# A change to a kernel

A Trainium2 kernel in raw Bass. Each change is traced through the code before it is run; then its result is given, and at the end why.

## The reference

~~~python
import numpy as np
import jax
import jax.numpy as jnp
def _softmax(x, axis=-1):
    return jax.nn.softmax(x, axis=axis)
def _gelu(x):
    return jax.nn.gelu(x, approximate=True)
def _silu(x):
    return jax.nn.silu(x)
def _sigmoid(x):
    return jax.nn.sigmoid(x)
def _layernorm(x, axis=-1, eps=1e-05):
    m = jnp.mean(x, axis=axis, keepdims=True)
    v = jnp.var(x, axis=axis, keepdims=True)
    return (x - m) / jnp.sqrt(v + eps)
def _scatter_add(tgt, idx, src, axis=0):
    return tgt.at[idx].add(src)
def _segment_sum(src, seg, n):
    return jax.ops.segment_sum(src, seg, n)
kernel_name = 'mk_audio_tower_d1_tok_audfeat1024_r4_b60842'
def setup_inputs(seed: int=0):
    np.random.seed(seed)
    _w = jnp.asarray
    def _rec_inputs():
        import jax
        import jax.numpy as jnp
        _rk = jax.random.key(seed)
        x = -0.000105767 + 0.999885 * jax.random.normal(jax.random.fold_in(_rk, 1), (32, 256, 256), jnp.float32)
        return x
    x = _rec_inputs()
    def _L0_tok_setup():
        import jax, jax.numpy as jnp
        import numpy as np
        B, NP1, D = (64, 577, 256)
        key = jax.random.key(seed)
        k1, k2, k3 = jax.random.split(key, 3)
        X = jax.random.normal(k1, (B, NP1, D), dtype=jnp.float32)
        W = jax.random.normal(k2, (2 * D, D), dtype=jnp.float32) * (1.0 / np.sqrt(2 * D))
        b = jax.random.normal(k3, (D,), dtype=jnp.float32) * 0.01
        return {'X': X, 'W': W, 'b': b}
    _L0_tok_all = _L0_tok_setup()
    _L0_tok_in = {k: v for k, v in _L0_tok_all.items() if k in ('W', 'b')}
    del _L0_tok_all
    def _L0_attn_setup():
        import jax, jax.numpy as jnp
        import numpy as np
        import math
        NUM_BUCKETS = 32
        MAX_DISTANCE = 128
        N_HEAD = 16
        HEAD_DIM = 64
        HIDDEN = 256
        def _rel_buckets(S):
            half = NUM_BUCKETS // 2
            max_exact = half // 2
            coeff = (half - max_exact) / math.log(MAX_DISTANCE / max_exact)
            pos = jnp.arange(S, dtype=jnp.int32)
            rel = pos[None, :] - pos[:, None]
            arel = jnp.abs(rel)
            base = jnp.where(rel > 0, half, 0)
            distant = max_exact + (jnp.log(jnp.maximum(arel, 1).astype(jnp.float32) / max_exact) * coeff).astype(jnp.int32)
            distant = jnp.minimum(distant, half - 1)
            return base + jnp.where(arel < max_exact, arel, distant)
        key = jax.random.key(seed)
        k1, k2, k3, k4 = jax.random.split(key, 4)
        B, S = (2, 512)
        std = 1.0 / math.sqrt(HIDDEN)
        x = jax.random.normal(k1, (B, S, HIDDEN), dtype=jnp.float32)
        emb_weight = jax.random.normal(k2, (NUM_BUCKETS, N_HEAD), dtype=jnp.float32) * 0.5
        qkv_w = jax.random.normal(k3, (3 * N_HEAD * HEAD_DIM, HIDDEN), dtype=jnp.float32) * std
        o_w = jax.random.normal(k4, (HIDDEN, N_HEAD * HEAD_DIM), dtype=jnp.float32) * std
        return {'x': x, 'emb_weight': emb_weight, 'qkv_w': qkv_w, 'o_w': o_w}
    _L0_attn_all = _L0_attn_setup()
    _L0_attn_in = {k: v for k, v in _L0_attn_all.items() if k in ('emb_weight', 'qkv_w', 'o_w')}
    del _L0_attn_all
    def _L0_ffn_setup():
        import jax, jax.numpy as jnp
        import numpy as np
        DIM = 256
        HIDDEN = 768
        SCALE = 1.0 / 127.0
        def _dequant(w_int, dtype):
            return w_int.astype(dtype) * jnp.asarray(SCALE, dtype)
        key = jax.random.key(seed)
        k_x, k_g, k_u, k_d = jax.random.split(key, 4)
        x = jax.random.normal(k_x, (4, 512, DIM), dtype=jnp.float32)
        w_gate = jax.random.randint(k_g, (HIDDEN, DIM), -127, 128, dtype=jnp.int32)
        w_up = jax.random.randint(k_u, (HIDDEN, DIM), -127, 128, dtype=jnp.int32)
        w_down = jax.random.randint(k_d, (DIM, HIDDEN), -127, 128, dtype=jnp.int32)
        return {'x': x, 'w_gate': w_gate, 'w_up': w_up, 'w_down': w_down}
    _L0_ffn_all = _L0_ffn_setup()
    _L0_ffn_in = {k: v for k, v in _L0_ffn_all.items() if k in ('w_gate', 'w_up', 'w_down')}
    del _L0_ffn_all
    return {'x': x, 'L0_tok_W': _L0_tok_in['W'], 'L0_tok_b': _L0_tok_in['b'], 'L0_attn_emb_weight': _L0_attn_in['emb_weight'], 'L0_attn_qkv_w': _L0_attn_in['qkv_w'], 'L0_attn_o_w': _L0_attn_in['o_w'], 'L0_ffn_w_gate': _L0_ffn_in['w_gate'], 'L0_ffn_w_up': _L0_ffn_in['w_up'], 'L0_ffn_w_down': _L0_ffn_in['w_down']}
def reference(x, L0_tok_W, L0_tok_b, L0_attn_emb_weight, L0_attn_qkv_w, L0_attn_o_w, L0_ffn_w_gate, L0_ffn_w_up, L0_ffn_w_down):
    import jax
    import jax.numpy as jnp
    def _L0_tok_ref(X, W, b):
        import jax, jax.numpy as jnp
        import numpy as np
        B, NP1, D = (64, 577, 256)
        readout = X[:, :1, :]
        other = X[:, 1:, :]
        d = other.shape[-1]
        W1, W2 = (W[:d], W[d:])
        proj = jnp.einsum('bpd,de->bpe', other, W1) + jnp.einsum('bod,de->boe', readout, W2) + b
        return jax.nn.gelu(proj, approximate=False)
    def _L0_attn_ref(x, emb_weight, qkv_w, o_w):
        import jax, jax.numpy as jnp
        import numpy as np
        import math
        NUM_BUCKETS = 32
        MAX_DISTANCE = 128
        N_HEAD = 16
        HEAD_DIM = 64
        HIDDEN = 256
        def _rel_buckets(S):
            half = NUM_BUCKETS // 2
            max_exact = half // 2
            coeff = (half - max_exact) / math.log(MAX_DISTANCE / max_exact)
            pos = jnp.arange(S, dtype=jnp.int32)
            rel = pos[None, :] - pos[:, None]
            arel = jnp.abs(rel)
            base = jnp.where(rel > 0, half, 0)
            distant = max_exact + (jnp.log(jnp.maximum(arel, 1).astype(jnp.float32) / max_exact) * coeff).astype(jnp.int32)
            distant = jnp.minimum(distant, half - 1)
            return base + jnp.where(arel < max_exact, arel, distant)
        B, S, D = x.shape
        qkv = x @ qkv_w.T
        qkv = qkv.reshape(B, S, 3, N_HEAD, HEAD_DIM)
        q = qkv[:, :, 0].transpose(0, 2, 1, 3)
        k = qkv[:, :, 1].transpose(0, 2, 1, 3)
        v = qkv[:, :, 2].transpose(0, 2, 1, 3)
        bias = emb_weight[_rel_buckets(S)]
        bias = bias.transpose(2, 0, 1)[None]
        scale = HEAD_DIM ** (-0.5)
        scores = jnp.einsum('bhqd,bhkd->bhqk', q, k) * scale + bias
        attn = jax.nn.softmax(scores, axis=-1)
        a = jnp.einsum('bhqk,bhkd->bhqd', attn, v)
        a = a.transpose(0, 2, 1, 3).reshape(B, S, N_HEAD * HEAD_DIM)
        return a @ o_w.T
    def _L0_ffn_ref(x, w_gate, w_up, w_down):
        import jax, jax.numpy as jnp
        import numpy as np
        DIM = 256
        HIDDEN = 768
        SCALE = 1.0 / 127.0
        def _dequant(w_int, dtype):
            return w_int.astype(dtype) * jnp.asarray(SCALE, dtype)
        wg = _dequant(w_gate, x.dtype)
        wu = _dequant(w_up, x.dtype)
        wd = _dequant(w_down, x.dtype)
        gate = jnp.einsum('bsd,hd->bsh', x, wg)
        up = jnp.einsum('bsd,hd->bsh', x, wu)
        h = jax.nn.silu(gate) * up
        return jnp.einsum('bsh,dh->bsd', h, wd)
    h = _L0_tok_ref(x, L0_tok_W, L0_tok_b)
    h = h + _L0_attn_ref(_layernorm(h, axis=-1), L0_attn_emb_weight, L0_attn_qkv_w, L0_attn_o_w)
    h = h + _L0_ffn_ref(_layernorm(h, axis=-1), L0_ffn_w_gate, L0_ffn_w_up, L0_ffn_w_down)
    return h
_drawn_inputs = setup_inputs
def setup_inputs(seed=0):
    import zlib
    import numpy as np
    out = dict(_drawn_inputs(seed))
    spreads = {}
    factors = {}
    for name, (base, spread) in spreads.items():
        noise = np.random.default_rng([zlib.crc32(name.encode()), seed]).standard_normal(out[name].shape)
        drawn = base * np.exp(spread * noise) if base else spread * noise
        out[name] = jnp.asarray(drawn.astype(out[name].dtype))
    for name, factor in factors.items():
        out[name] = (out[name] * factor).astype(out[name].dtype)
    return out
~~~

## The kernel

This version passes the check below. Parts that the changes do not touch are left out, as marked.

~~~python
import math
from contextlib import ExitStack
from functools import partial
import numpy as np
import concourse.bass as bass
from concourse import mybir
F32 = mybir.dt.float32
F32R = mybir.dt.float32r
I32 = mybir.dt.int32
ALU = mybir.AluOpType
ACT = mybir.ActivationFunctionType
P = 128
B, T, D = 32, 256, 256
S = T - 1
EVEN = S // 16 * 16
SLOTS = 4
H, DH = 16, 64
PAIRS = H // 2
INNER = H * DH
F = 768
KD = D // P
MT = F // P
TT = T // P
BUCKETS, MAX_DISTANCE = 32, 128
EPS = 1e-5
W_SCALE = 1.0 / 127.0
Q_SCALE = DH ** -0.5
HIGHEST = 3.0e38
REL = 2 * T - 1
WINDOW = T + P
PARTS = ((0, 0), (0, 1), (1, 0))
LHS_HI_ONLY = ((0, 0), (0, 1))
RHS_HI_ONLY = ((0, 0), (1, 0))
# ... lines 34 to 43 left out
def count(per_batch, batch, k=0):
    return batch * per_batch + (k + 1)
def tower_kernel(nc, x_cols, readout, tok_w, tok_b, emb, one_hot, w_qk, w_v, w_o, w_gate, w_up,
                 w_down, out):
    r_dram = nc.dram_tensor("readout_rows", [B, D], F32, kind="Internal").ap()
    rel_dram = nc.dram_tensor("bias_rows", [H, REL + 1], F32, kind="Internal").ap()
    ctx = ExitStack()
    with ctx:
        def sb(name, shape, dt=F32, where=ctx):
            return where.enter_context(nc.sbuf_tensor(name, shape, dt))
        def sem(name):
            return ctx.enter_context(nc.semaphore(name))
# ... lines 56 to 65 left out
        ps = ctx.enter_context(nc.psum_tensor("ps", [P, 8, 512], F32))
# ... lines 67 to 85 left out
        NST, CH = 5, 512
        GATED = 2
# ... lines 88 to 108 left out
        V_GROUP = ((1, 0), (0, 0), (0, 1), (1, 1))
        GU_BANK = (7, 3, 7, 7, 3, 7)
        LAST_GU_BANK = (1, 2, 4, 5, 3, 0)
        pieces = []
        def piece(src, dst, is_int, scale, k, ks, n, w):
            src3 = src.rearrange("(k p) n -> p k n", p=P)
            pieces.append((src3[:, k:k + ks, n:n + w], dst[:, 0, k:k + ks, n:n + w],
                           dst[:, 1, k:k + ks, n:n + w], is_int, ks, w, scale))
        def rows(src, dst, is_int, scale, columns, w=CH):
            for n in columns:
                for k in range(KD):
                    piece(src, dst, is_int, scale, k, 1, n, w)
        rows(w_qk, wqk, False, -Q_SCALE, (0,))
        rows(w_qk, wqk, False, 1.0, (INNER,))
        rows(w_v, wv, False, 1.0, (0,))
        rows(w_qk, wqk, False, -Q_SCALE, (CH,))
        rows(w_qk, wqk, False, 1.0, (INNER + CH,))
        rows(w_v, wv, False, 1.0, (CH,))
        for k in range(0, PAIRS, 2):
            piece(w_o, wo, False, 1.0, k, 2, 0, D)
        for src, dst in ((w_gate, wg), (w_up, wu)):
            rows(src, dst, True, 1.0, (0,))
            rows(src, dst, True, 1.0, (CH,), F - CH)
        for k in range(0, MT, 2):
            piece(w_down, wd, True, 1.0, k, 2, 0, D)
        QK_FIRST, V_FIRST, QK_ALL, V_ALL = 4, 6, 10, 12
        integer_pieces = [n for n, p in enumerate(pieces) if p[3]]
        POOL_PIECES = (13, 14, 15)
        FIRST_INT = min(integer_pieces)
        def dve_count(n):
            return n + 1 - sum(k <= n for k in POOL_PIECES)
        def pool_count(n):
            return sum(k <= n for k in POOL_PIECES)
        PIECES_AT = {0: (6, 7, 8), 1: (9, 10), 2: (11, 12), 3: (13,), 4: (14, 15, 16), 5: (17, 18),
                     6: (19, 20), 7: (21, 22, 23), 8: (24, 25), 9: (26,)}
        def stage(n):
            _, _, _, is_int, ks, w, _ = pieces[n]
            s = staged[:, n % NST, 0:ks * w].rearrange("p (k n) -> p k n", k=ks)
            return s.bitcast(I32) if is_int else s
        w1_in = sem("w1_in")
        w1_hi, w1_lo = sem("w1_hi"), sem("w1_lo")
        x_hi, x_lo = sem("x_hi"), sem("x_lo")
        hot_in = sem("hot_in")
        r_in = sem("r_in")
        piece_in = [sem(f"piece_in{s}") for s in range(NST)]
        piece_hi = sem("piece_hi")
        int_hi = sem("int_hi")
        piece_lo = sem("piece_lo")
        wo_piece_lo = sem("wo_piece_lo")
        rel_mm = sem("rel_mm")
        rel_out = sem("rel_out")
        rel_stored = sem("rel_stored")
        r_mm = sem("r_mm")
        r_out = sem("r_out")
        r_stored = sem("r_stored")
        bias_in = [sem(f"bias_in{g}") for g in range(PAIRS)]
        lo_summed = sem("lo_summed")
        table_set = sem("table_set")
        lo_mm = sem("lo_mm")
        lo_reduced = sem("lo_reduced")
        x_in = [sem(f"x_in{s}") for s in range(SLOTS)]
# ... lines 170 to 192 left out
        prob_done = sem("prob_done")
        pT_mm, pT_hi, pT_lo = sem("pT_mm"), sem("pT_hi"), sem("pT_lo")
        av_mm, o_moved, o_added = sem("av_mm"), sem("o_moved"), sem("o_added")
        o_hi, o_lo = sem("o_hi"), sem("o_lo")
# ... lines 197 to 205 left out
        def token_tile(batch):
            return xt[:, batch % SLOTS].rearrange("p k n -> p (k n)").rearrange("p (t n) -> p t n", t=TT)
        def pair(G):
            return divmod(G, PAIRS) if 0 <= G < B * PAIRS else None
        def columns(batch):
            return xt[:, batch % SLOTS].rearrange("p k n -> p (k n)")
        def columns_split(part):
            return hnT[:, part].rearrange("p k n -> p (k n)")
        def readout_tile(batch):
            return heads[:] if batch == 1 else r_rows
        def tok_bank(batch):
            return {0: bank_f, 1: bank_a}.get(batch, bank_s[0])
        def ln_bank(n, batch):
            return bank_f if n == 1 or batch == 1 else bank_t[1]
        def gated_tile(batch, m):
            return prob[:, m // 4, m // 2 % 2, m % 2, :] if batch == B - 1 else gated[:, m % GATED, :]
        def v_bank(n, batch):
            return bank_s[0] if n in (0, 3) and batch > 0 else bank_f
        def gu_bank(batch, m):
            return LAST_GU_BANK[m] if batch == B - 1 else GU_BANK[m]
        def down_bank(batch):
            return bank_f if batch == B - 1 else bank_s[0]
        def transposed(a, half):
            return pT[:, :, a].rearrange("p h k (t s q) -> p h (k t) s q", t=TT, s=2)[:, :, :, half, :]
        def transposed_in(half):
            return ps[:, bank_t[half], :].rearrange("p (h k q) -> p h k q", h=2, q=DH)
        BRANCH_AT = PAIRS + 5
        def run(step, start=0, end=B * PAIRS + 4):
            for G in range(start, end):
                i, g = divmod(G, PAIRS)
                step(G, i, g, 1 <= i < B, i < B - 1)
        with nc.Block() as block:
            @block.sync
            def _(sp):
                def load_x(batch):
                    sp.dma_start(xt[:, batch % SLOTS], x_cols[batch]).then_inc(x_in[batch % SLOTS], 16)
                def load_r(batch):
                    sp.wait_ge(lnT_mm[0], count(1, batch - 1))
                    sp.dma_start(r_rows, r_dram[batch:batch + 1, :].broadcast_to([P, D])
                                 ).then_inc(r_rows_in, 16)
                def load_piece(n):
                    if n >= NST:
                        if n - NST in POOL_PIECES:
                            sp.wait_ge(wo_piece_lo, pool_count(n - NST))
                        else:
                            sp.wait_ge(piece_lo, dve_count(n - NST))
                    sp.dma_start(stage(n), pieces[n][0]).then_inc(piece_in[n % NST], 16)
                def load_bias(g):
                    window = bass.AP(tensor=rel_dram.tensor, offset=2 * g * (REL + 1),
                                     ap=[[1, P], [REL + 1, 2], [1, WINDOW]])
                    sp.dma_start(bias[:, 2 * g:2 * g + 2, :], window).then_inc(bias_in[g], 16)
                def store(batch):
                    rows = token_tile(batch)
                    sp.wait_ge(out_done, count(1, batch))
                    sp.dma_start(out[batch, 0:P, :], rows[:, 0, :]).then_inc(out_free, 16)
                    sp.dma_start(out[batch, P:EVEN, :], rows[0:EVEN - P, 1, :]).then_inc(out_free, 16)
                    sp.dma_start(out[batch, EVEN:S, :], rows[EVEN - P:S - P, 1, :]).then_inc(out_free, 16)
                sp.dma_start(rt[:], readout.rearrange("(k p) n -> p k n", p=P)).then_inc(r_in, 16)
                sp.dma_start(w2[:], tok_w[D:2 * D, :].rearrange("(k p) n -> p k n", p=P)).then_inc(r_in, 16)
                load_x(0)
                sp.dma_start(w1_raw, tok_w[0:D, :].rearrange("(k p) n -> p k n", p=P)).then_inc(w1_in, 16)
                for n in range(QK_FIRST):
                    load_piece(n)
                load_x(1)
                load_piece(QK_FIRST)
                load_piece(QK_FIRST + 1)
                sp.wait_ge(rel_stored, 16)
                load_bias(0)
                for n in range(V_FIRST, len(pieces)):
                    load_piece(n)
                    if n == 6:
                        load_bias(1)
                    if n == 9:
                        load_bias(2)
                    if n in (11, 13, 15, 17, 19):
                        load_bias((n - 5) // 2)
                    if n == 20:
                        sp.wait_ge(tok_mm, 2)
                        sp.wait_ge(w1_lo, 1)
                        load_x(2)
                sp.wait_ge(r_stored, 16)
                load_r(2)
                for i in range(1, B + 2):
                    if i == 1:
                        sp.wait_ge(lo_summed, len(integer_pieces))
                        load_x(3)
                    else:
                        store(i - 2)
                        if i + 2 < B:
                            sp.wait_ge(out_free, 48 * (i - 1))
                            load_x(i + 2)
                    if i + 2 < B:
                        load_r(i + 2)
                sp.wait_ge(out_free, 48 * B)
            @block.gpsimd
            def _(pool):
                pool.memset(ones_row[:], 1.0).then_inc(consts, 1)
                pool.memset(ones_col[:], 1.0).then_inc(consts, 1)
                pool.memset(table[:], 1.0).then_inc(consts, 1)
                pool.memset(ident[:], 0.0).then_inc(consts, 1)
                pool.wait_ge(consts, 4)
                pool.affine_select(out=ident[:], in_=ident[:], compare_op=ALU.not_equal, fill=1.0,
                                   base=0, pattern=[[-1, P]], channel_multiplier=1).then_inc(consts, 1)
                pool.memset(minus_half[:], -0.5).then_inc(consts, 1)
                pool.memset(prob[:], 0.0).then_inc(consts, 1)
                pool.wait_ge(consts, 7)
                def piece_low(n):
                    _, hi, lo, _, _, _, _ = pieces[n]
                    pool.wait_ge(piece_hi, n + 1)
                    pool.tensor_tensor(lo, stage(n), hi.bitcast(F32), ALU.subtract).then_inc(wo_piece_lo, 1)
                def layer_rstd(n, batch):
                    pool.wait_ge(ln_var[n], count(1, batch))
                    pool.tensor_scalar(var_eps[:, n, :], mean_var[:, n, :, 1], EPS, None, ALU.add
                                       ).then_inc(ln_eps[n], 1)
                    pool.wait_ge(ln_eps[n], count(1, batch))
                    pool.tensor_tensor(rstd[:, n, :], var_eps[:, n, :], minus_half[:], ALU.pow
                                       ).then_inc(ln_rstd[n], 1)
                def normalise(n, batch):
                    pool.wait_ge(ln_rstd[n], count(1, batch))
                    src = token_tile(batch)
                    for t in range(TT):
                        ins = pool.tensor_scalar(normed[:, t, :], src[:, t, :], mean_var[:, n, t, 0:1],
                                                 rstd[:, n, t:t + 1], ALU.subtract, ALU.mult)
                    ins.then_inc(ln_done[n], 1)
                def normalise_probs(batch, g):
                    for hh in range(2):
                        pool.wait_ge(inv_done, count(H, batch, 2 * g + hh))
                        pr = prob[:, g % 2, hh, :, 0:S]
                        by = inv[:, g % 2, hh].rearrange("p (t a) -> p t a", a=1).broadcast_to([P, TT, S])
                        pool.tensor_tensor(pr, pr, by, ALU.mult).then_inc(prob_done, 1)
                def heads_split(batch, g):
                    pool.wait_ge(o_added, count(PAIRS, batch, g))
                    pool.sem_inc(passed, 1)
                    pool.tensor_copy(oT[:, g % 2, 0, :], heads[:]).then_inc(o_hi, 1)
                    pool.wait_ge(o_hi, count(PAIRS, batch, g))
                    pool.tensor_tensor(oT[:, g % 2, 1, :], heads[:],
                                       oT[:, g % 2, 0, :].bitcast(F32), ALU.subtract).then_inc(o_lo, 1)
                def gated_lo(batch, m):
                    pool.wait_ge(h_hi, count(MT, batch, m))
                    pool.tensor_tensor(hT[:, m, 1, :], gated_tile(batch, m), hT[:, m, 0, :].bitcast(F32),
                                       ALU.subtract).then_inc(h_lo, 1)
                def columns_lo(batch):
                    pool.wait_ge(x_hi, batch - 1)
                    pool.tensor_tensor(columns_split(1), columns(batch), columns_split(0).bitcast(F32),
                                       ALU.subtract).then_inc(x_lo, 1)
                def integer_high(n):
                    pool.wait_ge(piece_in[n % NST], 16 * (n // NST + 1))
                    pool.tensor_copy(pieces[n][1], stage(n)).then_inc(int_hi, 1)
                layer_rstd(0, 0)
                def step(G, i, g, prev, nxt):
                    if g == 4 and prev:
                        normalise(1, i - 1)
                    if pair(G - 3):
                        heads_split(*pair(G - 3))
                    if pair(G - 1):
                        normalise_probs(*pair(G - 1))
                    if g == 2 and nxt:
                        layer_rstd(0, i + 1)
                    if g == 3 and i > 0:
                        layer_rstd(1, i - 1)
                    if g == 4 and nxt:
                        if prev:
                            pool.wait_ge(lnT_mm[1], count(1, i - 1))
                        normalise(0, i + 1)
                    if g == 5 and prev:
                        gated_lo(i - 1, 0)
                        gated_lo(i - 1, 1)
                    if g == 6 and prev:
                        gated_lo(i - 1, 2)
                    if g == 7 and prev:
                        gated_lo(i - 1, 3)
                        gated_lo(i - 1, 4)
                    if g == 0 and i >= 2:
                        gated_lo(i - 2, 5)
                    if g == 0 and prev and nxt:
                        columns_lo(i + 1)
                    for n in PIECES_AT.get(G - 1, ()):
                        if n in POOL_PIECES:
                            piece_low(n)
                    for n in PIECES_AT.get(G, ()):
                        if n >= FIRST_INT:
                            integer_high(n)
                run(step)
                for m in range(MT):
                    gated_lo(B - 1, m)
            @block.tensor
            def _(pe):
                def split_mm(dst, lhs, rhs, ks, start=True, stop=True, skip=False, parts=PARTS):
                    mm = None
                    n, last = 0, len(ks) * len(parts) - 1
                    for k in ks:
                        for a, b in parts:
                            mm = pe.matmul(dst, lhs(a, k), rhs(b, k), start=(start and n == 0),
                                           stop=(stop and n == last), skip_group_check=skip)
                            n += 1
                    return mm
                def first_tokens(batch):
                    pe.wait_ge(x_in[batch % SLOTS], 16 * (batch // SLOTS + 1))
                    for t in range(TT):
                        for k in range(KD):
                            mm = pe.matmul(ps[:, tok_bank(batch), t * D:(t + 1) * D],
                                           xt[:, batch % SLOTS, k, t * P:(t + 1) * P],
                                           w1_raw[:, k, :], start=(k == 0), stop=(k == KD - 1))
                    mm.then_inc(tok_mm, 1)
# ... lines 410 to 418 left out
                def readout_row(batch):
                    dst = ps[:, (bank_s[1], bank_o)[batch], 0:D]
                    for k in range(KD):
                        pe.matmul(dst, rt[:, k, batch:batch + 1].broadcast_to([P, P]), w2[:, k, :],
                                  start=(k == 0), stop=False)
                    pe.matmul(dst, ones_row[:], b_row[:], start=False, stop=True).then_inc(row_mm, 1)
                def keep_busy(n, bank=bank_qk):
                    for _ in range(n):
                        pe.matmul(ps[:, bank, 0:P], ident[:], ident[:], start=True, stop=True)
                def norm_transposed(n, batch):
                    pe.wait_ge(ln_done[n], count(1, batch))
# ... lines 430 to 452 left out
                def scores(batch, g):
                    pe.wait_ge(qk_lo, count(PAIRS, batch, g))
                    if batch * PAIRS + g > 0:
                        pe.wait_ge(biased, count(H, batch, 2 * g - 1))
                    for t in range(TT):
                        for n, (a, b) in enumerate(PARTS):
                            for hh in range(2):
                                r = slice(hh * DH, (hh + 1) * DH)
                                mm = pe.matmul(ps[:, bank_s[hh], t * T:(t + 1) * T],
                                               qk[r, g % 2, a, t * P:(t + 1) * P],
                                               qk[r, g % 2, b, T:2 * T], start=(n == 0), stop=(n == 2))
                    mm.then_inc(s_mm, 1)
                def probs_transposed(batch, g):
                    for hh in range(2):
                        pe.wait_ge(prob_done, count(H, batch, 2 * g + hh))
                        for k in range(TT):
                            for t in range(TT):
                                for half in range(2):
                                    r = slice(half * DH, (half + 1) * DH)
                                    c = ((hh * TT + k) * TT + t) * DH
                                    mm = pe.transpose(ps[:, bank_t[half], c:c + DH],
                                                      prob[r, g % 2, hh, t, k * P:(k + 1) * P], ident[r, r])
                    mm.then_inc(pT_mm, 1)
                def values_probs(batch, g):
                    if g % 4 == 0:
                        pe.wait_ge(v_lo, count(4, batch, g // 4 * 2 + 1))
                    pe.wait_ge(pT_lo, count(H, batch, 2 * g + 1))
                    for hh in range(2):
                        for b in range(2):
                            for k in range(TT):
                                mm = pe.matmul(ps[:, bank_a, hh * T:(hh + 1) * T],
                                               v[:, k, g, hh * P:(hh + 1) * P], pT[:, hh, b, k, :],
                                               start=(b == 0 and k == 0), stop=(b == 1 and k == 1))
                    mm.then_inc(av_mm, 1)
                def project(batch, g):
                    pe.wait_ge(o_lo, count(PAIRS, batch, g))
                    if batch == 0 and g == 0:
                        pe.wait_ge(piece_lo, dve_count(V_ALL))
                    elif batch == 0 and g % 2 == 0:
                        pe.wait_ge(wo_piece_lo, pool_count(V_ALL + g // 2))
                    for t in range(TT):
                        mm = split_mm(ps[:, bank_o, t * D:(t + 1) * D],
                                      lambda a, k: oT[:, g % 2, a, t * P:(t + 1) * P],
                                      lambda b, k: wo[:, b, k, :], [g],
                                      start=(g == 0 and t == 0), stop=(g == PAIRS - 1), skip=True)
                    if g == PAIRS - 1:
                        mm.then_inc(op_mm, 1)
                def gate_up(batch, m, has_lo):
                    if m == 0:
                        pe.wait_ge(lnT_lo[1], count(1, batch))
                    for j, w in enumerate((wg, wu)):
                        mm = split_mm(ps[:, gu_bank(batch, m), j * T:(j + 1) * T],
                                      lambda a, k: w[:, a, k, m * P:(m + 1) * P],
                                      lambda b, k: hnT[:, b, k, :], range(KD),
                                      parts=PARTS if has_lo else LHS_HI_ONLY)
                    mm.then_inc(gu_mm, 1)
                def down(batch, has_lo, tiles=range(MT)):
                    for m in tiles:
                        pe.wait_ge(h_lo, count(MT, batch, m))
                        for t in range(TT):
                            mm = split_mm(ps[:, down_bank(batch), t * D:(t + 1) * D],
                                          lambda a, k: hT[:, k, a, t * P:(t + 1) * P],
                                          lambda b, k: wd[:, b, k, :], [m],
                                          start=(m == 0 and t == 0), stop=(m == MT - 1), skip=True,
                                          parts=PARTS if has_lo else RHS_HI_ONLY)
                    if m == MT - 1:
                        mm.then_inc(dn_mm, 1)
                def low_halves():
                    pe.wait_ge(v_lo, count(4, 1, 2))
                    pe.wait_ge(lo_summed, len(integer_pieces))
                    pe.matmul(ps[0:1, bank_f, 0:len(integer_pieces)], ones_col[:],
                              lo_sums[:, 0:len(integer_pieces)], start=True, stop=True).then_inc(lo_mm, 1)
                def step(has_lo, G, i, g, prev, nxt):
                    def early():
                        if g == 0 and i < B:
# ... lines 528 to 530 left out
                        if g == 1 and i < B:
                            if nxt and i > 0:
                                pe.wait_ge(biased, count(H, i, 0))
                                tokens(i + 1)
# ... lines 535 to 555 left out
                        if g == 5 and prev:
                            pe.wait_ge(pT_lo, count(H, i, 6))
                            gate_up(i - 1, 1, has_lo)
                        if g == 6 and nxt:
                            if i > 0:
                                pe.wait_ge(pT_lo, count(H, i, 8))
                            else:
                                pe.wait_ge(v_lo, count(4, 0, 3))
                            norm_transposed(0, i + 1)
                        if g == 7 and prev:
                            pe.wait_ge(pT_lo, count(H, i, 10))
                            gate_up(i - 1, 4, has_lo)
                    def score_banks_free():
                        if g == 1 and nxt and i > 0:
                            pe.wait_ge(pre_done, count(1, i + 1))
                        if g == 2 and i >= 2:
# ... lines 572 to 576 left out
                    def transpose_banks_free():
# ... lines 578 to 580 left out
                        if g == 5 and prev:
                            pe.wait_ge(gated_done, count(MT, i - 1, 1))
                        if g == 6 and nxt:
                            pe.wait_ge(lnT_lo[0], count(1, i + 1))
                        if g == 7 and prev:
# ... lines 586 to 655 left out
                pe.wait_ge(hot_in, 32)
                pe.matmul(ps[0:H, bank_s[0], 0:REL], emb_sb[:], hot_sb[:], start=True, stop=True
                          ).then_inc(rel_mm, 1)
                readout_row(1)
                first_tokens(1)
                norm_transposed(0, 0)
                for k in range(KD):
                    pe.matmul(ps[0:B, bank_t[0], 0:D], rt[:, k, :], w2[:, k, :], start=(k == 0), stop=False)
                pe.matmul(ps[0:B, bank_t[0], 0:D], ones_row[:, 0:B], b_row[:], start=False, stop=True
                          ).then_inc(r_mm, 1)
                queries_keys(0, 0)
                run(partial(step, True), 0, BRANCH_AT)
                has_lo = pe.value_load(ffn_has_lo[:], min_val=0, max_val=1)
                with pe.If(has_lo == 0):
                    run(partial(step, False), BRANCH_AT)
                    finish(False)
                with pe.Else():
                    run(partial(step, True), BRANCH_AT)
                    finish(True)
            @block.scalar
            def _(act):
                def piece_high(n):
                    _, hi, _, _, _, _, scale = pieces[n]
                    act.wait_ge(piece_in[n % NST], 16 * (n // NST + 1))
                    act.activation(hi, stage(n), ACT.Copy, scale=scale).then_inc(piece_hi, 1)
# ... lines 681 to 689 left out
                def row_copied(batch):
                    act.wait_ge(row_mm, batch + 1)
                    act.activation(readout_tile(batch), ps[:, (bank_s[1], bank_o)[batch], 0:D], ACT.Copy
                                   ).then_inc(row_out, 1)
                def token_weights_hi():
                    act.wait_ge(w1_in, 16)
                    act.activation(w1[:, 0], w1_raw, ACT.Copy).then_inc(w1_hi, 1)
# ... lines 697 to 703 left out
                def gelu(batch):
                    act.wait_ge(pre_done, count(1, batch))
                    act.activation(token_tile(batch), token_tile(batch), ACT.Gelu).then_inc(gelu_done, 1)
                def norm_hi(n, batch):
                    act.wait_ge(lnT_mm[n], count(1, batch))
                    dst = (xnT, hnT)[n]
                    act.activation(dst[:, 0].rearrange("p k n -> p (k n)"), ps[:, ln_bank(n, batch), :], ACT.Copy
                                   ).then_inc(lnT_hi[n], 1)
                def queries_keys_hi(batch, g):
                    act.wait_ge(qk_mm, count(PAIRS, batch, g))
                    act.activation(qk[:, g % 2, 0], ps[:, bank_qk, :], ACT.Copy).then_inc(qk_hi, 1)
                def values_hi(batch, n):
                    t, half = V_GROUP[n]
                    act.wait_ge(v_mm, count(4, batch, n))
                    dst = v[:, t, half * 4:half * 4 + 4, :].rearrange("p g (s d) -> p g s d", d=DH)
                    src = ps[:, v_bank(n, batch), :].rearrange("p (g s d) -> p g s d", s=2, d=DH)
                    act.activation(dst[:, :, 0:4:3, :], src, ACT.Copy).then_inc(v_hi, 1)
                def exps(batch, g, hh):
                    act.wait_ge(biased, count(H, batch, 2 * g + hh))
                    for t in range(TT):
                        pr = prob[:, g % 2, hh, t, 0:S]
                        ex = act.activation(pr, pr, ACT.Exp, bias=neg_top[:, g % 2, hh, t:t + 1],
                                            scale=-1.0, accum_out=total[:, g % 2, hh, t:t + 1])
                    ex.then_inc(exp_done, 1)
                def probs_hi(batch, g):
                    act.wait_ge(pT_mm, count(PAIRS, batch, g))
                    for half in (1, 0):
                        act.activation(transposed(0, half), transposed_in(half), ACT.Copy).then_inc(pT_hi, 1)
                def heads_moved(batch, g):
                    act.wait_ge(av_mm, count(PAIRS, batch, g))
                    act.activation(moved[:], ps[:, bank_a, :], ACT.Copy).then_inc(o_moved, 1)
                def tanh(batch, m):
                    act.wait_ge(gu_mm, count(MT, batch, m))
                    if batch < B - 1 and m >= GATED:
                        act.wait_ge(h_lo, count(MT, batch, m - GATED))
                    act.activation(gated_tile(batch, m), ps[:, gu_bank(batch, m), 0:T], ACT.Tanh, scale=0.5 * W_SCALE
                                   ).then_inc(tanh_done, 1)
                def gated_hi(batch, m):
                    act.wait_ge(gated_done, count(MT, batch, m))
                    act.activation(hT[:, m, 0, :], gated_tile(batch, m), ACT.Copy).then_inc(h_hi, 1)
                def step(G, i, g, prev, nxt):
                    if pair(G - 2):
                        probs_hi(*pair(G - 2))
# ... lines 747 to 752 left out
                    if g == 5 and prev:
                        tanh(i - 1, 0)
                    if g == 0 and prev and nxt:
                        columns_hi(i + 1)
                    if g == 7 and pair(G + 1):
# ... lines 758 to 785 left out
                    if G == 3:
                        token_weights_hi()
                    if g == 1 and nxt and i > 0:
                        gelu(i + 1)
                    if g == 3 and 0 < i < B:
                        values_hi(i, 2)
                    if g == 5 and prev:
                        gated_hi(i - 1, 0)
                    if g == 6 and nxt:
                        norm_hi(0, i + 1)
                    for n in PIECES_AT.get(G - 2, ()):
                        if n >= FIRST_INT:
                            sum_lo(n)
                    for n in PIECES_AT.get(G, ()):
                        if n < FIRST_INT:
                            piece_high(n)
                    if pair(G - 2):
# ... lines 803 to 844 left out
            def _(dve):
                def piece_low(n):
                    _, hi, lo, _, _, _, scale = pieces[n]
                    if n < FIRST_INT:
                        dve.wait_ge(piece_hi, n + 1)
                    else:
                        dve.wait_ge(int_hi, n - FIRST_INT + 1)
                    if scale == 1.0:
                        dve.tensor_tensor(lo, stage(n), hi.bitcast(F32), ALU.subtract).then_inc(piece_lo, 1)
                    else:
                        dve.scalar_tensor_tensor(lo, stage(n), scale, hi.bitcast(F32), ALU.mult,
                                                 ALU.subtract).then_inc(piece_lo, 1)
                def token_weights_lo():
                    dve.wait_ge(w1_hi, 1)
                    dve.tensor_tensor(w1[:, 1], w1_raw, w1[:, 0].bitcast(F32),
                                      ALU.subtract).then_inc(w1_lo, 1)
                def pre_gelu(batch):
# ... lines 862 to 870 left out
                    ins.then_inc(pre_done, 1)
                def layer_sums(n, batch, ready):
                    dve.wait_ge(ready, count(1, batch))
                    for t in range(TT):
                        ins = dve.bn_stats(stats[:, n, t, :], token_tile(batch)[:, t, :])
                    ins.then_inc(ln_stats[n], 1)
                def layer_var(n, batch):
                    dve.wait_ge(ln_stats[n], count(1, batch))
                    dve.sem_inc(passed, 1)
                    for t in range(TT):
                        ins = dve.bn_aggr(mean_var[:, n, t, :], stats[:, n, t, :])
                    ins.then_inc(ln_var[n], 1)
# ... lines 883 to 889 left out
                def norm_lo(n, batch):
                    dst = (xnT, hnT)[n]
                    dve.wait_ge(lnT_hi[n], count(1, batch))
                    dve.tensor_tensor(dst[:, 1].rearrange("p k n -> p (k n)"), ps[:, ln_bank(n, batch), :],
                                      dst[:, 0].rearrange("p k n -> p (k n)").bitcast(F32), ALU.subtract
                                      ).then_inc(lnT_lo[n], 1)
                def queries_keys_lo(batch, g):
                    dve.wait_ge(qk_hi, count(PAIRS, batch, g))
                    dve.tensor_tensor(qk[:, g % 2, 1], ps[:, bank_qk, :], qk[:, g % 2, 0].bitcast(F32),
                                      ALU.subtract).then_inc(qk_lo, 1)
                def values_lo(batch, n):
                    t, half = V_GROUP[n]
                    dve.wait_ge(v_hi, count(4, batch, n))
                    dst = v[:, t, half * 4:half * 4 + 4, :].rearrange("p g (s d) -> p g s d", d=DH)
                    src = ps[:, v_bank(n, batch), :].rearrange("p (g s d) -> p g s d", s=2, d=DH)
                    dve.tensor_tensor(dst[:, :, 1:3, :], src, dst[:, :, 0:4:3, :].bitcast(F32),
                                      ALU.subtract).then_inc(v_lo, 1)
                def falling(h, first):
                    at = bias[:, h, first:first + 1]
                    return bass.AP(tensor=at.tensor, offset=at.offset, ap=[at.ap[0], [-1, S]])
                def add_bias(batch, g, hh):
                    dve.wait_ge(s_mm, count(PAIRS, batch, g))
                    if batch == 0:
                        dve.wait_ge(bias_in[g], 16)
                    dve.sem_inc(passed, 1)
                    for t in range(TT):
                        b0 = (TT - 1 - t) * P
                        ins = dve.tensor_tensor_reduce(
                            prob[:, g % 2, hh, t, 0:S], ps[:, bank_s[hh], t * T:t * T + S],
                            falling(2 * g + hh, WINDOW - 1 - b0), 1.0, HIGHEST, ALU.add, ALU.min,
                            neg_top[:, g % 2, hh, t:t + 1])
                    ins.then_inc(biased, 1)
                def probs_lo(batch, g, half):
                    dve.wait_ge(pT_hi, count(H, batch, 2 * g + 1 - half))
                    dve.tensor_tensor(transposed(1, half), transposed_in(half),
                                      transposed(0, half).bitcast(F32), ALU.subtract).then_inc(pT_lo, 1)
                def inverse(batch, g, hh):
                    dve.wait_ge(exp_done, count(H, batch, 2 * g + hh))
                    dve.reciprocal(inv[:, g % 2, hh], total[:, g % 2, hh]).then_inc(inv_done, 1)
                def heads_added(batch, g):
                    dve.wait_ge(o_moved, count(PAIRS, batch, g))
                    if batch * PAIRS + g > 0:
                        dve.wait_ge(o_lo, batch * PAIRS + g)
                    dve.tensor_tensor(heads[0:DH, :], ps[0:DH, bank_a, 0:T], moved[DH:P, 0:T],
                                      ALU.add)
                    dve.tensor_tensor(heads[DH:P, :], ps[DH:P, bank_a, T:2 * T], moved[0:DH, T:2 * T],
                                      ALU.add).then_inc(o_added, 1)
                def residual(batch):
                    dve.wait_ge(op_mm, count(1, batch))
                    rows = token_tile(batch).rearrange("p t n -> p (t n)")
                    dve.tensor_tensor(rows, ps[:, bank_o, :], rows, ALU.add).then_inc(h1_done, 1)
                def gating(batch, m):
                    dve.wait_ge(tanh_done, count(MT, batch, m))
                    th = gated_tile(batch, m)
                    dve.scalar_tensor_tensor(th, th, 1.0, ps[:, gu_bank(batch, m), 0:T],
                                             ALU.add, ALU.mult).then_inc(gate_done, 1)
                    dve.wait_ge(gate_done, count(MT, batch, m))
                    dve.tensor_tensor(th, th, ps[:, gu_bank(batch, m), T:2 * T], ALU.mult
                                      ).then_inc(gated_done, 1)
                def output(batch):
                    dve.wait_ge(dn_mm, count(1, batch))
                    flat = token_tile(batch).rearrange("p t n -> p (t n)")
                    dve.scalar_tensor_tensor(flat, ps[:, down_bank(batch), :], 0.5 * W_SCALE ** 3, flat,
                                             ALU.mult, ALU.add).then_inc(out_done, 1)
                def step(G, i, g, prev, nxt):
                    if g == 2 and pair(G - 3):
                        heads_added(*pair(G - 3))
                    if i > 0 and g in (5, 7) and pair(G - 2):
                        probs_lo(*pair(G - 2), 1)
                    if pair(G - 1) and G > 1:
                        add_bias(*pair(G - 1), 1)
                    if (i == 0 or g not in (5, 7)) and pair(G - 2):
                        probs_lo(*pair(G - 2), 1)
                    if pair(G - 2):
                        probs_lo(*pair(G - 2), 0)
                    if g == 2 and i < B and i != 1:
                        values_lo(i, 1)
                    if g == 3 and i > 0:
                        residual(i - 1)
                    if pair(G - 1) and G > 1:
                        inverse(*pair(G - 1), 0)
                    if g == 1 and nxt and i > 0:
                        pre_gelu(i + 1)
                    if g == 2 and nxt:
                        layer_sums(0, i + 1, gelu_done)
                    if g == 2 and i >= 2:
                        output(i - 2)
                    if g == 3 and i > 0:
                        layer_sums(1, i - 1, h1_done)
                    if g == 5 and prev:
                        gating(i - 1, 0)
                    if g == 7 and prev:
                        gating(i - 1, 3)
                    if pair(G - 1) and G > 1:
                        inverse(*pair(G - 1), 1)
                    if g == 4 and 0 < i < B:
                        values_lo(i, 3)
                    if G in (4, 5):
                        values_lo(0, G - 2)
                    if g == 4 and prev:
                        norm_lo(1, i - 1)
                    if g == 5 and prev:
                        gating(i - 1, 1)
                    if g == 6 and prev:
                        gating(i - 1, 2)
                    if g == 6 and nxt:
                        norm_lo(0, i + 1)
                    if g == 7 and prev:
                        gating(i - 1, 4)
                    if g == 0 and 0 < i < B:
                        values_lo(i, 0)
                    if g == 0 and i >= 2:
                        gating(i - 2, 5)
                    if G == 0:
                        values_lo(0, 0)
                        add_bias(0, 0, 0)
                    if pair(G + 1):
                        queries_keys_lo(*pair(G + 1))
                    if G == 0:
                        add_bias(0, 0, 1)
                        inverse(0, 0, 0)
                        inverse(0, 0, 1)
                    if g == 1 and i == 1:
                        values_lo(i, 1)
                    if g == 2 and nxt:
                        layer_var(0, i + 1)
                    if g == 3 and i > 0:
                        layer_var(1, i - 1)
                    if g == 3 and i == B:
                        normalise(1, B - 1)
                    if g == 3 and 0 < i < B:
                        values_lo(i, 2)
                    if G == 4:
                        token_weights_lo()
                    for n in PIECES_AT.get(G, ()):
                        if n < FIRST_INT and n not in POOL_PIECES:
                            piece_low(n)
                    for n in PIECES_AT.get(G - 1, ()):
                        if n >= FIRST_INT:
                            piece_low(n)
                    if g != 1 and pair(G - 2):
                        heads_added(*pair(G - 2))
                    if pair(G) and G > 0:
                        add_bias(i, g, 0)
                    if G == PAIRS + 3:
                        any_low_half()
                def any_low_half():
                    dve.wait_ge(lo_mm, 1)
                    dve.tensor_reduce(lo_sum[:], ps[0:1, bank_f, 0:len(integer_pieces)], mybir.AxisListType.X,
                                      ALU.max).then_inc(lo_reduced, 1)
                    dve.wait_ge(lo_reduced, 1)
                    dve.tensor_scalar(ffn_has_lo[:], lo_sum[:], 0.0, None, ALU.is_gt).then_inc(lo_reduced, 1)
                piece_low(0)
                piece_low(1)
                pre_gelu(0)
                dve.wait_ge(rel_mm, 1)
                dve.tensor_scalar(rel_sb, ps[0:H, bank_s[0], 0:REL], -1.0, None, ALU.mult
                                  ).then_inc(rel_out, 1)
                layer_sums(0, 0, gelu_done)
                layer_var(0, 0)
                piece_low(2)
                piece_low(3)
                normalise(0, 0)
                pre_gelu(1)
                norm_lo(0, 0)
                piece_low(4)
                piece_low(5)
                queries_keys_lo(0, 0)
                dve.wait_ge(r_mm, 1)
# ... lines 1059 to 1064 left out
def kernel(x, L0_tok_W, L0_tok_b, L0_attn_emb_weight, L0_attn_qkv_w, L0_attn_o_w, L0_ffn_w_gate,
# ... lines 1066 to 1088 left out
    args = [nc.dram_tensor(name, a.shape, mybir.dt.from_np(a.dtype), kind="ExternalInput").ap()
            for name, a in arrays.items()]
    out = nc.dram_tensor("out", [B, S, D], F32, kind="ExternalOutput").ap()
# ... lines 1092 to 1095 left out
~~~

## The check

Each version is built for the chip and then run in the instruction-level simulator with its race detector on. The run must end, and the outputs must be finite and agree with the reference within bounds. A version can fail by a data race, a semaphore race, a deadlock, NaN or inf, wrong values, a read of memory that it has not written, or a refusal by the build. The simulator fills memory that was never written with NaN and refuses most reads of bytes that still belong to an earlier tile.

## Change 1, to the kernel above

~~~diff
--- before.py
+++ after.py
@@ -139,8 +139,8 @@
             return n + 1 - sum(k <= n for k in POOL_PIECES)
         def pool_count(n):
             return sum(k <= n for k in POOL_PIECES)
-        PIECES_AT = {0: (6, 7, 8), 1: (9, 10), 2: (11, 12), 3: (13,), 4: (14, 15, 16), 5: (17, 18),
-                     6: (19, 20), 7: (21, 22, 23), 8: (24, 25), 9: (26,)}
+        PIECES_AT = {0: (6, 7, 8), 2: (9, 10, 11), 3: (12, 13), 4: (14, 15, 16), 5: (17, 18), 6: (19, 20),
+                     7: (21, 22), 8: (23, 24), 9: (25, 26)}
         def stage(n):
             _, _, _, is_int, ks, w, _ = pieces[n]
             s = staged[:, n % NST, 0:ks * w].rearrange("p (k n) -> p k n", k=ks)
@@ -279,7 +279,7 @@
                         load_bias(2)
                     if n in (11, 13, 15, 17, 19):
                         load_bias((n - 5) // 2)
-                    if n == 20:
+                    if n == 17:
                         sp.wait_ge(tok_mm, 2)
                         sp.wait_ge(w1_lo, 1)
                         load_x(2)
@@ -375,10 +375,10 @@
                     if g == 7 and prev:
                         gated_lo(i - 1, 3)
                         gated_lo(i - 1, 4)
+                    if g == 0 and prev and nxt:
+                        columns_lo(i + 1)
                     if g == 0 and i >= 2:
                         gated_lo(i - 2, 5)
-                    if g == 0 and prev and nxt:
-                        columns_lo(i + 1)
                     for n in PIECES_AT.get(G - 1, ()):
                         if n in POOL_PIECES:
                             piece_low(n)
@@ -476,13 +476,14 @@
                 def values_probs(batch, g):
                     if g % 4 == 0:
                         pe.wait_ge(v_lo, count(4, batch, g // 4 * 2 + 1))
-                    pe.wait_ge(pT_lo, count(H, batch, 2 * g + 1))
-                    for hh in range(2):
-                        for b in range(2):
+                    for b, ready in enumerate((pT_hi, pT_lo)):
+                        pe.wait_ge(ready, count(H, batch, 2 * g + 1))
+                        for hh in range(2):
                             for k in range(TT):
                                 mm = pe.matmul(ps[:, bank_a, hh * T:(hh + 1) * T],
                                                v[:, k, g, hh * P:(hh + 1) * P], pT[:, hh, b, k, :],
-                                               start=(b == 0 and k == 0), stop=(b == 1 and k == 1))
+                                               start=(b == 0 and k == 0 and hh == 0),
+                                               stop=(b == 1 and k == 1), skip_group_check=True)
                     mm.then_inc(av_mm, 1)
                 def project(batch, g):
                     pe.wait_ge(o_lo, count(PAIRS, batch, g))
@@ -954,6 +955,8 @@
                 def step(G, i, g, prev, nxt):
                     if g == 2 and pair(G - 3):
                         heads_added(*pair(G - 3))
+                    if G == 2:
+                        values_lo(0, 1)
                     if i > 0 and g in (5, 7) and pair(G - 2):
                         probs_lo(*pair(G - 2), 1)
                     if pair(G - 1) and G > 1:
@@ -962,7 +965,7 @@
                         probs_lo(*pair(G - 2), 1)
                     if pair(G - 2):
                         probs_lo(*pair(G - 2), 0)
-                    if g == 2 and i < B and i != 1:
+                    if g == 2 and 1 < i < B:
                         values_lo(i, 1)
                     if g == 3 and i > 0:
                         residual(i - 1)
@@ -1021,14 +1024,14 @@
                         values_lo(i, 2)
                     if G == 4:
                         token_weights_lo()
-                    for n in PIECES_AT.get(G, ()):
-                        if n < FIRST_INT and n not in POOL_PIECES:
-                            piece_low(n)
-                    for n in PIECES_AT.get(G - 1, ()):
-                        if n >= FIRST_INT:
-                            piece_low(n)
+                    low = [n for n in PIECES_AT.get(G, ()) if n < FIRST_INT and n not in POOL_PIECES]
+                    low += [n for n in PIECES_AT.get(G - 1, ()) if n >= FIRST_INT]
+                    for n in low[:1]:
+                        piece_low(n)
                     if g != 1 and pair(G - 2):
                         heads_added(*pair(G - 2))
+                    for n in low[1:]:
+                        piece_low(n)
                     if pair(G) and G > 0:
                         add_bias(i, g, 0)
                     if G == PAIRS + 3:
~~~

### Trace

1. The diff, hunk by hunk.
 - `PIECES_AT`: step 1 loses 9 and 10, step 2 has 9, 10, 11, step 3 has 12, 13, and the integer tail shifts.
 - SP: `load_x(2)` moves from after piece 17+3 to after piece 17.
 - Pool: `columns_lo(i+1)` goes before `gated_lo(i-2,5)`; touches `hnT[:,1]`, `x_lo`.
 - PE `values_probs`: loop order becomes b, hh, k. It waits `pT_hi` for b=0 and `pT_lo` for b=1, with one `start` for `bank_a` and `skip_group_check=True`.
 - DVE: `values_lo(0,1)` moves to the front of step 2.
 - DVE: the first low piece stays before `heads_added`, the rest go after it.

2. Piece numbering: QK and V take 0..11, `w_o` takes 12..15, gate/up take 16..23 and down takes 24..26, so `FIRST_INT` is 16. The new table lists 6..26 once each, in order. DVE handles 6,7,8 at step 0, then 9,10,11 at 2, 12 at 3, 16 at 5, 17,18 at 6, 19,20 at 7, 21,22 at 8, 23,24 at 9, 25,26 at 10. Pool handles 13 at 4 and 14,15 at 5. `piece_lo` rises in the order that `dve_count` assumes.

3. Does the five-slot ring stall? Load n waits for the low half of n-5. Piece 11 waits for 6 (step 0), 12 and 13 for 7 and 8 (step 0), 14 to 16 for 9 to 11 (step 2), 17 for 12 (step 3), 18 for 13 (Pool step 4). Piece 22 waits for 17 (step 6), 24 for 19 (step 7), and 26 for 21 (step 8). Each is used at a later step than its release; 26 is used at step 9. The ring closes.

4. Can the moved `load_x(2)` block SP for ever? It waits `tok_mm` 2 and `w1_lo` 1. `token_weights_lo()` is at DVE `G == 4`; it waits `w1_hi`, given at ACT `G == 3`. Pieces up to 17 and `load_bias(6)` are already issued, and piece 18 is first needed at step 5. Neither engine needs a later SP load to get there. The waits that guard the slot are the same two. The tile declarations are left out, so another alias of slot 2 cannot be checked.

5. Integer tail: `sum_lo(26)` stays at ACT step 11, and 25 joins it there. `low_halves` waits `lo_summed` for all 11, so the branch value still sees every low half. Gate and up of batch 0 start around step 12, after piece 23 at DVE step 9.

6. Pool swap. `gated_lo(i-2,5)` waited `h_hi`, which follows `gated_done` and `gu_mm` of tile 5, the last reader of `hnT`. Does `columns_lo` now overwrite `hnT[:,1]` under that reader? It still has `pool.wait_ge(x_hi, batch - 1)`. `columns_hi` writes `hnT[:,0]`, which the last `split_mm` of `gate_up` also reads, including its final product `(1, 0)`. An ordering good for the high half is good for the low half, because `x_hi` follows it. The body of `columns_hi` is left out, so this rests on that relation. On ACT, `columns_hi(i+1)` comes at `g == 0`, and no printed line there needs tile 5's `h_lo`.

7. `values_probs`, accumulation. The first matmul (b=0, hh=0, k=0) starts `bank_a` and writes columns 0..255 on 128 partitions. The Trainium skill's PSUM page states that such a start clears the bits of the whole 2 KiB bank over the written quadrants. hh=1, k=0 then finds clear bits on columns 256..511 and overwrites; hh=1, k=1 and all four b=1 matmuls per side add. No second start clears the partial sum. The sum is v times (hi + lo), as before.

8. Are the operands ready? `pT_hi` index 2g+1 means both halves of this pair: `probs_hi` gives two increments. It writes `transposed(0, half)`, that is `pT[:, :, 0]`, the b=0 operand. b=1 reads `pT[:, :, 1]` after both `pT_lo`. `v` keeps its `v_lo` wait.

9. Is `pT` overwritten early? `av_mm` is still on the last matmul, so `heads_moved` and `heads_added` still follow every read. DVE writes the next pair's low half after `heads_added(q)`. ACT's exact position for `heads_moved` is left out, but its signal is unchanged.

10. Is `bank_a` free when b=0 starts? Formerly `pT_lo` of pair q+1 came from DVE after `heads_added(q)`. `pT_hi` comes from ACT and does not itself wait for that read. In a steady step q+3, `scores(q+3)` waits `biased` of (q+2, 1), which DVE gives after `heads_added(q)`. At g=2 the delayed `heads_added(*pair(G-3))` also stands before that `add_bias`. If `scores` precedes `values_probs` on PE, the read is ordered.

11. Tail: at G=257 there is no `scores`. `values_probs(255)` then needs `heads_added(254)`, done at the end of DVE step 256. `project(254)` waits `o_lo`, which follows it, and would close this if it comes first. The PE call order is in lines 586 to 655, left out, so neither a race nor full closure is shown.

12. `values_lo(0,1)` at the front of DVE step 2 waits `v_hi` 2. If PE or ACT produced it only after `biased` of (1,1), a cycle would form. It needs weight pieces 4 and 5, from the prologue, and the bank freed by `values_lo(0,0)` at step 0. Its PE and ACT positions are left out; no cycle follows from printed lines.

13. Pieces 10 and 11 now follow `heads_added(0)`, which needs `values_probs(0)`. Piece 12 at DVE step 3 stands before `heads_added(1)` but after `queries_keys_lo(4)`. `project(0,0)` waits for it, so PE must issue `queries_keys(0,4)` first; this order is also not printed.

14. Weighing: counts, ring slots, accumulation and operand readiness hold. The riskiest access is the b=0 write of `bank_a` against `heads_added` of the previous pair. In steady state the `biased` wait in `scores` closes it if `scores` precedes `values_probs` on PE; in the tail it leans on `project`'s `o_lo` wait, if that comes first. A cycle in the first steps comes second. No printed line forces a failure, so the forecast is a pass with real doubt about the tail.

Verdict before the run: it passes the check (chance of passing: 64 in 100).

### Result

The version passed the check. It also gave the right result on a Trainium2 chip.

## Why change 1 passed

A near version gave wrong values:

~~~text
output 0 (32, 255, 256): relative error 8.773e-01 (under 2e-2 is asked for); farthest at (9, 125, 88): -1952.7581787109375 for 2922.792724609375
~~~

From that version to this one (the hunks that bear on the fault; 6 others are left out):

~~~diff
--- before.py
+++ after.py
@@ -483,6 +483,6 @@
                                 mm = pe.matmul(ps[:, bank_a, hh * T:(hh + 1) * T],
                                                v[:, k, g, hh * P:(hh + 1) * P], pT[:, hh, b, k, :],
-                                               start=(b == 0 and k == 0), stop=(b == 1 and k == 1),
-                                               skip_group_check=True)
+                                               start=(b == 0 and k == 0 and hh == 0),
+                                               stop=(b == 1 and k == 1), skip_group_check=True)
                     mm.then_inc(av_mm, 1)
                 def project(batch, g):
~~~

The easiest place to break was the new loop order in `values_probs`. With b outermost, the hh=0 and hh=1 halves of `bank_a` are two accumulations open at once in one 2 KiB bank and the same quadrants. The line that keeps it right is `start=(b == 0 and k == 0 and hh == 0)`. The Trainium skill's PSUM page gives the deciding rule: a start clears the has_written bits of the whole bank over the written quadrants, not the data, and a matmul without it overwrites where the bit is clear and adds where it is set. So hh=1, k=0 overwrites on clear bits and everything later adds.

The near version had `start=(b == 0 and k == 0)` with `skip_group_check=True`. Its start at hh=1, k=0 clears the hh=0 bits after that half holds its b=0 sum. At b=1, the hh=0 matmul for k=0 then overwrites that sum, and k=1 adds to it, leaving only v times the low part of the probabilities for the even head of each pair. The message, relative error 8.773e-01 with finite values, fits the loss of nearly all of half the heads. The message names no instruction, and six differing hunks are not printed; the printed hunk is enough by itself to give this loss. Before the change, hh was outermost, so each half was complete before the next start.

The trace in hindsight. The forecast was right. Step 7 decided it: one start, clear bits on columns 256..511, and "No second start clears the partial sum". That is the mechanism the near version breaks. Step 14 ranked `bank_a` against `heads_added` as riskiest instead, yet steps 7 and 8 had closed the real risk.
Two details are false, and neither changes the forecast. Step 7 says "all four b=1 matmuls per side": hh and k each take two values, so there are four b=1 matmuls in all, two per side. Step 6 calls `(1, 0)` the final product of the last `split_mm`: that holds for `PARTS`, but with `has_lo` false the parts are `LHS_HI_ONLY`, whose final product is `(0, 1)` and reads `hnT[:, 1]`; `gu_mm` is on the last matmul in either case.
Steps 4, 6, 9, 10, 11, 12 and 13 rested on left-out lines. The pass settles, for the check, the doubts on the tail, on the `v_hi` wait at `G == 2`, and on piece 12 before `heads_added`; the chip run gave the right result.

To carry over. When a matmul loop is reordered so that two column ranges of one PSUM bank and the same quadrants accumulate at the same time, check that only the first matmul issued there carries `start`, above all where `skip_group_check=True` is added.
